# A change to a kernel

A Trainium2 kernel in raw Bass. Each change is traced through the code before it is run; then its result is given, and at the end why.

## The inputs

From the reference program:

~~~python
kernel_name = 'mk_lm_tower_d1_tok_ids1024_r4_229b86'
~~~

The reference program's inputs, by name, type and shape:

~~~text
x: int32 [64, 256]
L0_tok_freq_real_w: float32 [50257, 32]
L0_tok_freq_imag_w: float32 [50257, 32]
L0_tok_mode_weights: float32 [32]
L0_tok_phase_offset: float32 [32]
L0_tok_fte_w: float32 [64, 256]
L0_tok_fte_b: float32 [256]
L0_tok_pos_phases: float32 [1024, 256]
L0_tok_afno_wr: float32 [8, 32, 32, 32]
L0_tok_afno_wi: float32 [8, 32, 32, 32]
L0_tok_ln1_g: float32 [256]
L0_tok_ln1_b: float32 [256]
L0_tok_mlp_w1: float32 [256, 1024]
L0_tok_mlp_b1: float32 [1024]
L0_tok_mlp_w2: float32 [1024, 256]
L0_tok_mlp_b2: float32 [256]
L0_tok_ln2_g: float32 [256]
L0_tok_ln2_b: float32 [256]
L0_attn_Wq: float32 [256, 256]
L0_attn_bq: float32 [256]
L0_attn_Wk: float32 [256, 256]
L0_attn_bk: float32 [256]
L0_attn_Wv: float32 [256, 256]
L0_attn_bv: float32 [256]
L0_attn_q_conv: float32 [256, 4]
L0_attn_k_conv: float32 [256, 4]
L0_attn_v_conv: float32 [256, 4]
L0_attn_Wa: float32 [256, 16]
L0_attn_ba: float32 [16]
L0_attn_Wb: float32 [256, 16]
L0_attn_bb: float32 [16]
L0_attn_Wg: float32 [256, 256]
L0_attn_bg: float32 [256]
L0_attn_gn_scale: float32 [256]
L0_attn_gn_bias: float32 [256]
L0_attn_Wo: float32 [256, 256]
L0_attn_bo: float32 [256]
L0_ffn_ternary_weight: int32 [256, 256]
L0_ffn_bias: float32 [256]
L0_ffn_act_scale: float32 []
~~~

## The kernel

This version passes the check below. Parts that the changes do not touch are left out, as marked.

~~~python
import math
from contextlib import ExitStack
import concourse.bass as bass
import numpy as np
from concourse import mybir
FP32 = mybir.dt.float32
BF16 = mybir.dt.bfloat16
FP16 = mybir.dt.float16
INT32 = mybir.dt.int32
ALU = mybir.AluOpType
ACT = mybir.ActivationFunctionType
AX = mybir.AxisListType
P = 128
SLOTS = 2
# ... lines 15 to 19 left out
def done(n):
    return n + 1 + HEAD_START
def stored_to(n):
    return 16 * (n + 1)
class Steps:
    def __init__(self, eng, sem):
        self.eng, self.sem, self.base, self.n = eng, sem, 0, 0
    def at(self, base):
        self.base, self.n = base, 0
    def __call__(self, ins):
# ... lines 30 to 39 stand in the diff
    for k in range(most):
        turn(k, k)
        if between is not None:
            between(k)
    if rounds > 0:
        with eng.Fori(0, rounds) as i:
            for w in range(unroll):
                turn(i * unroll + most + w, most + w)
    for k in range(most + max(rounds, 0) * unroll, items + most):
        turn(k, k)
class Scope:
# ... lines 51 to 57 left out
    def sb(self, name, shape, dt=FP32):
        return self.ctx.enter_context(self.nc.sbuf_tensor(f"{self.tag}_{name}", shape, dt))
    def ps(self, name, shape, dt=FP32):
        return self.ctx.enter_context(self.nc.psum_tensor(f"{self.tag}_{name}", shape, dt))
    def sem(self, name):
        self.held.append(self.nc.alloc_semaphore(f"{self.tag}_{name}"))
        return self.held[-1]
    def sems(self, name, n=SLOTS):
        return [self.sem(f"{name}{i}") for i in range(n)]
class Halves:
    def __init__(self, s, mixed_sb, dims):
        D, H, NH, H2 = dims["D"], dims["H"], dims["NH"], dims["D"] // P
        HK, NW = H // P, 4 * H2 * D + H2 * 2 * NH
        self.w1 = s.sb("w1", [P, 2, H2, H], FP16)
        self.wp = s.sb("wp", [P, 2, NW], FP16)
# ... lines 73 to 78 stand in the diff
        self.w1_whole = whole[:, 0:H2 * H].rearrange("p (c n) -> p c n", c=H2)
        self.w1_scaled = whole[:, H2 * H:2 * H2 * H]
        self.wp_whole = whole[:, 2 * H2 * H:2 * H2 * H + NW]
ROW_SCALE, WEIGHT_MAX = 1024.0, 16384.0
class Constants:
    def __init__(self, kept, dims):
        B, D = dims["B"], dims["D"]
        H2, NT = D // P, 2 * dims["T"] // P
        at = 0
        def take(words, dt=FP32):
            nonlocal at
            at += words
            view = kept[:, at - words:at]
# ... lines 92 to 98 left out
        self.gn = take(2 * H2).rearrange("p (k c) -> p k c", k=2)
        self.half = take(NT)
# ... lines 101 to 107 stand in the diff
    cols, scale_cols = halves.cols, halves.scale_cols
    w1_whole, w1_scaled, wp_whole = halves.w1_whole, halves.w1_scaled, halves.wp_whole
# ... lines 110 to 117 stand in the diff
        whole_turns = s.sb("whole_turns", [P, TH, D])
        cosp = s.sb("cosp", [P, TH, D])
        sinp = s.sb("sinp", [P, TH, D])
        fte_a = s.sb("fte_a", [F, D])
# ... lines 122 to 128 stand in the diff
        by_sin = s.sb("by_sin", [P, FLY, TH, D])
        x = s.sb("x", [P, FLY, TH, D])
# ... lines 131 to 134 left out
        loaded = s.sem("loaded")
        weights_loaded, w1_by_row, w_step, max_taken, max_turned, diag_ready, max_spread, bias_done, scales_known, w_high = (
            s.sem("weights_loaded"), s.sem("w1_by_row"), s.sem("w_step"), s.sem("max_taken"), s.sem("max_turned"), s.sem("diag_ready"),
# ... lines 138 to 140 left out
        padded = s.sem("padded")
        v_step, a_step = s.sem("v_step"), s.sem("a_step")
# ... lines 143 to 149 stand in the diff
        rows_copied = s.sem("rows_copied")
        projected = s.sem("projected")
# ... lines 152 to 155 left out
        stored = s.sems("stored", FLY)
        matrices_loaded = s.sem("matrices_loaded")
# ... lines 158 to 164 stand in the diff
                sp.dma_start(fte_a[:], d["fte_w"]).then_inc(loaded, 16)
                sp.dma_start(fte_b[0:M, :], d["fte_w"][M:F, :]).then_inc(loaded, 16)
                sp.dma_start(fte_b[M:F, :], d["fte_w"][0:M, :]).then_inc(loaded, 16)
                sp.wait_ge(padded, 1)
                sp.dma_start(weights[F:F + 1, :], d["fte_bias"].rearrange("(a n) -> a n", a=1)).then_inc(loaded, 16)
                for h in range(2):
                    part = slice(h * M, (h + 1) * M)
                    sp.dma_start(col[part, 0:1], d["mode_weights"].rearrange("(n a) -> n a", a=1)).then_inc(loaded, 16)
                    sp.dma_start(col[part, 1:2], d["phase"].rearrange("(n a) -> n a", a=1)).then_inc(loaded, 16)
# ... lines 174 to 179 stand in the diff
                sp.dma_start(wp_whole[:, 4 * H2 * D:NW].rearrange("p (c n) -> p c n", c=H2),
                             d["wab"].rearrange("(c p) n -> p c n", p=P)).then_inc(weights_loaded, 16)
                def store(b, slot):
                    sp.wait_ge(placed, done(b))
                    sp.dma_start(d["residual"][bass.ds(b, 1)].rearrange("a p c n -> p (a c) n"), x[:, slot])\
                        .then_inc(stored[slot], 16)
                with sp.Fori(0, B // FLY) as i:
                    sp.dma_start(afno_sb[:, bass.ds(i * CHUNKS, CHUNKS)],
                                 d["afno"][bass.ds(i * CHUNKS, CHUNKS)].rearrange("c p g r n -> p c g r n"))\
# ... lines 189 to 192 left out
                for slot in range(FLY):
                    sp.wait_ge(stored[slot], stored_to(B // FLY))
            @block.gpsimd
            def _(pool):
                nc.gpsimd.memset(rows_t[F:P], 0.0).then_inc(ones_set, 1)
                pool.wait_ge(ones_set, 1)
# ... lines 199 to 230 stand in the diff
                soft_order = nc.vector.tensor_copy(col[:, 4:5], col[:, 3:4])
                soft_order.then_inc(soft_in, 1)
# ... lines 233 to 267 left out
                prepared = Steps(dve, w_step)
                def take_max(n, op, to, w):
# ... lines 270 to 276 stand in the diff
                        take_max(0, ALU.max, halves.maxes, w1_scaled)
                    elif k == 12:
                        take_max(1, ALU.min, halves.mins, wp_whole)
                    elif k == 15:
                        prepared(nc.vector.tensor_reduce(halves.maxes[:, 1:2], wp_whole, AX.X, ALU.max))
                        prepared(nc.vector.tensor_scalar(halves.mins[:], halves.mins[:], -1.0, None, ALU.mult))
                        nc.vector.tensor_tensor(halves.maxes[:], halves.maxes[:], halves.mins[:], ALU.max).then_inc(max_taken, 1)
                    elif k == 18:
                        dve.wait_ge(max_turned, 1)
                        prepared(nc.vector.tensor_reduce(halves.all_max[:], p_max[0:2, 0:P], AX.X, ALU.max))
                        nc.vector.tensor_scalar(halves.diag[:], ident[0:2, 0:2], halves.all_max[:], None, ALU.mult).then_inc(diag_ready, 1)
                    elif k == 21:
# ... lines 289 to 295 left out
                        nc.vector.tensor_tensor(halves.bias_up[:], p_bias[:, 0:HK], cols[:, 0:HK], ALU.add).then_inc(halves_ready, 1)
# ... lines 297 to 302 left out
                    elif k == 31:
                        dve.wait_ge(w_high, 2)
                        nc.vector.scalar_tensor_tensor(out=halves.wp[:, 1], in0=wp_whole, scalar=scale_cols[:, 2, 1:2],
                                                       in1=halves.wp[:, 0], op0=ALU.mult, op1=ALU.subtract).then_inc(halves_ready, 1)
                turns(dve, [(place, 0)], B, FLY, head=32, between=prepare)
                dve.wait_ge(halves_ready, 3)
            @block.scalar
            def _(act):
# ... lines 311 to 315 left out
                nc.scalar.activation(col[:, 7:8], col[:, 6:7], ACT.Ln).then_inc(soft_ln, 1)
                for n, (out, in_) in enumerate(((col[:, 9:10], col[:, 9:10]), (col[:, 11:12], col[:, 11:12]),
# ... lines 318 to 324 stand in the diff
                def copy_modes(b, slot):
                    act.wait_ge(transformed, done(b))
                    nc.scalar.activation(modes_sb[:, :, :, bass.ds(b, 1)],
                                         p_modes[slot % 2][:, 0:H2 * 3 * M].rearrange("p (h m) -> p h m", h=H2),
# ... lines 329 to 335 stand in the diff
                        last.then_inc(w1_by_row, 1)
                    elif k == 24:
                        act.wait_ge(scales_known, 1)
                        nc.scalar.activation(halves.w1[:, 0].rearrange("p c n -> p (c n)"), w1_scaled, ACT.Copy, scale=scale_cols[:, 2, 0:1])\
# ... lines 340 to 352 stand in the diff
                    pe.wait_ge(gathered[slot], (b - slot) * (16 * TH // FLY) + 16 * TH)
                    pe.wait_ge(rows_copied, done(b - 2))
                    pe.sem_inc(turn_gate, 1)
                    for c in range(TH):
                        last = nc.tensor.transpose(p_rows[slot % 2][0:F, c * P:(c + 1) * P], rows[:, slot, c], ident[:])
                    last.then_inc(rows_turned, 1)
                def project(b, slot):
                    pe.wait_ge(rows_copied, done(b))
                    pe.wait_ge(products, done(b - 2))
                    for c in range(TH):
# ... lines 363 to 365 left out
                def transform(b, slot):
                    pe.wait_ge(placed, done(b))
                    pe.wait_ge(modes_copied, done(b - 2))
                    for h in range(H2):
                        for c in range(TH):
                            last = nc.tensor.matmul(p_modes[slot % 2][:, h * 3 * M:(h + 1) * 3 * M],
                                                    x[:, slot, c, h * P:(h + 1) * P], dft[:, c],
                                                    start=(c == 0), stop=(c == TH - 1))
                    last.then_inc(transformed, 1)
                def prepare(k):
# ... lines 376 to 382 stand in the diff
                        if n == HK - 1:
                            last.then_inc(bias_done, 1)
                    elif k == 17:
                        pe.wait_ge(max_taken, 1)
                        nc.tensor.transpose(p_max[0:2, 0:P], halves.maxes[:], ident[:]).then_inc(max_turned, 1)
                    elif k == 20:
                        pe.wait_ge(diag_ready, 1)
                        nc.tensor.matmul(p_max[:, P:P + 2], halves.ones[:], halves.diag[:], start=True, stop=True).then_inc(max_spread, 1)
                turns(pe, [(turn_rows, 0), (project, 1), (transform, 2)], B, FLY, head=22, between=prepare)
def mix_modes(nc, dims, modes_sb, afno_sb, mixed_sb):
    B, D, M = dims["B"], dims["D"], dims["M"]
    H2, G = D // P, MODES_AT_ONCE
    NG = M // G
    with ExitStack() as ctx:
# ... lines 397 to 402 left out
        with nc.Block() as block:
# ... lines 404 to 419 left out
            def _(dve):
                dve.sem_inc(shrunk, HEAD_START)
                for h in range(H2):
                    with dve.Fori(0, NG // SLOTS) as i:
                        for slot in range(SLOTS):
# ... lines 425 to 430 left out
                            nc.vector.tensor_tensor(
                                mixed_sb[:, h, :, :, bass.ds((i * SLOTS + slot) * G, G)].rearrange("p b r g -> p g r b"),
# ... lines 433 to 435 left out
def layers(nc, d, dims, mixed_sb, halves):
    B, T, D, M, H = dims["B"], dims["T"], dims["D"], dims["M"], dims["H"]
    NH, TB = dims["NH"], dims["TB"]
    H2, NP, HK = D // P, B // 2, H // P
    NT = 2 * T // P
    W = 2 * T
    KC = dims["KC"]
# ... lines 443 to 445 left out
    HALVES = ((0, 0), (0, 1), (1, 0))
# ... lines 447 to 460 stand in the diff
        x2 = s.sb("x2", [P, NT, D])
        x3 = s.sb("x3", [P, SLOTS, NT, D])
        x3b = s.sb("x3b", [P, SLOTS, NT, D])
        x2_halves = s.sb("x2_halves", [P, SLOTS, 2, NT, D], FP16)
        x2t = s.sb("x2t", [P, 2, NT, H2, P], FP16)
# ... lines 466 to 470 left out
        xn_halves = s.sb("xn_halves", [P, SLOTS, 2, NT, D], FP16)
        xnt = s.sb("xnt", [P, 2, NT, H2, P], FP16)
# ... lines 473 to 484 left out
        p_h = [s.ps(f"p_h{i}", [P, 512]) for i in range(2)]
# ... lines 486 to 493 stand in the diff
        inverted, x2_ready = s.sem("inverted"), s.sem("x2_ready")
# ... lines 495 to 504 left out
        h_stored = s.sems("h_stored")
        proj_done, pre_ready, conv_step, conv_done, silu_done = (s.sem("proj_done"), s.sem("pre_ready"),
                                                                 s.sem("conv_step"), s.sem("conv_done"), s.sem("silu_done"))
        gate_ready, ab_ready = s.sem("gate_ready"), s.sem("ab_ready")
# ... lines 509 to 515 stand in the diff
                for sm in (*conv_stored, gate_stored, ab_stored, *h_stored):
# ... lines 517 to 525 stand in the diff
                def turn_x2(i, slot):
                    sp.wait_ge(x2_split, done(i))
# ... lines 528 to 537 left out
                def store_hidden(i, slot):
                    sp.wait_ge(h_out_ready, done(i))
                    sp.dma_start(d["hidden"][bass.ds(i, 1)].rearrange("a p c n -> p (a c) n"), h_out[:, slot])\
                        .then_inc(h_stored[slot], 16)
                def store_gates(i, slot):
                    sp.wait_ge(gate_ready, done(i * H2 + H2 - 1))
                    sp.dma_start(d["gate"][bass.ds(i, 1)].rearrange("a p c t -> p (a c) t"), gate[:]).then_inc(gate_stored, 16)
# ... lines 545 to 548 left out
                def store_qkv(i, slot):
                    for n in range(NQ):
                        kind, hf = n // H2, n % H2
                        sp.wait_ge(silu_done, done(i * NQ + n))
                        for bb in range(1 if isinstance(i, int) and i == NP - 1 else 2):
                            dst = d["qkv"][kind, :, bass.ds(i * 2 + bb, 1), hf * P:(hf + 1) * P, :]
# ... lines 555 to 557 left out
                turns(sp, [(turn_xn, 2), (turn_x2, 0), (store_qkv, 3), (store_gates, 2), (store_hidden, 1)], NP)
                for n in range(NQ):
                    sp.wait_ge(conv_stored[n], stored_to(2 * NP))
                sp.wait_ge(gate_stored, stored_to(NP))
                sp.wait_ge(ab_stored, stored_to(2 * NP))
                for slot in range(SLOTS):
                    sp.wait_ge(h_stored[slot], stored_to(NP // SLOTS))
            @block.gpsimd
            def _(pool):
                for sm in (mix_copied, x3_ready, x3b_ready, h_ready, h_out_ready):
                    pool.sem_inc(sm, HEAD_START)
                for n in range(3):
# ... lines 570 to 576 stand in the diff
                    pool.wait_ge(normed[n], done(i - 1))
                    pool.sem_inc(p_gate, 1)
# ... lines 579 to 582 left out
                    nc.gpsimd.tensor_tensor(q["rstd"][:], q["vare"][:], half[:], ALU.pow).then_inc(rstd_ready[n], 1)
# ... lines 584 to 587 left out
                def copy_modes(i, slot):
                    pool.wait_ge(mix_turned, done(i - SLOTS))
                    pool.sem_inc(p_gate, 1)
                    nc.gpsimd.tensor_copy(mix[:, slot], mixed_sb[:, :, bass.ds(i * 2, 2)].rearrange("p h b r m -> p h (b r m)"))\
# ... lines 592 to 613 left out
                turns(pool, [(third_norm, 3), (copy_modes, 0), (first_scales, 1), (second_scales, 2), (shift_x3, 1), (shift_h, 2),
                             (shift_x3_again, 1), (add_output_bias, 2)], NP)
            @block.vector
            def _(dve):
                for sm in (mix_t_ready, x2_ready, x2_split, xn_split, x3_scaled, x4_ready, h_scaled, conv_done):
                    dve.sem_inc(sm, HEAD_START)
# ... lines 620 to 628 stand in the diff
                    dve.wait_ge(mv_ready[n], done(i - 1))
                    for j in range(NT):
# ... lines 631 to 639 left out
                def front(i, slot):
# ... lines 641 to 652 left out
                def copy_modes_turned(i, slot):
# ... lines 654 to 656 left out
                def low_half(sems, i, slot, x, halves):
                    high, turned, split = sems
                    dve.wait_ge(high, done(i))
                    dve.wait_ge(turned, stored_to(i))
                    nc.vector.scalar_tensor_tensor(out=halves[:, slot, 1], in0=x, scalar=ROW_SCALE, in1=halves[:, slot, 0],
                                                   op0=ALU.mult, op1=ALU.subtract).then_inc(split, 1)
                def split_xn(i, slot):
                    low_half((xn_high, xn_turned, xn_split), i, slot, xn[:, slot], xn_halves)
                def front_scale(i, slot):
# ... lines 666 to 670 left out
                def convolve(i, numbers):
                    for n in numbers:
                        u = i * NQ + n
                        kind, hf = n // H2, n % H2
                        dve.wait_ge(pre_ready, done(u))
                        dve.wait_ge(conv_stored[n], stored_to(i * 2))
                        for k in range(KC):
                            tap = KC - 1 - k
                            w = cols[:, b_conv + n * KC + tap:b_conv + n * KC + tap + 1]
                            src = pre[:, n, :, tap:tap + T]
                            out = taps[:, k % 2] if k < KC - 1 else conv_out[:, n].rearrange("p (b t) -> p b t", t=T)
                            if k == 0:
                                dve.wait_ge(conv_done, done(u - 1))
                                ins = nc.vector.tensor_scalar(out, src, w, None, ALU.mult)
                            else:
                                dve.wait_ge(conv_step, (u * (KC - 1)) + k)
                                ins = nc.vector.scalar_tensor_tensor(out=out, in0=src, scalar=w, in1=taps[:, (k - 1) % 2],
                                                                     op0=ALU.mult, op1=ALU.add)
                            ins.then_inc(conv_done if k == KC - 1 else conv_step, 1)
                def after_mlp(i, slot):
# ... lines 691 to 700 left out
                def scale_h(i, slot):
# ... lines 702 to 705 left out
                def third_stats(i, slot):
                    dve.wait_ge(h_ready, done(i))
                    norm_stats(2, i, h[:, slot])
                def convolve_first(i, slot):
# ... lines 710 to 717 stand in the diff
                    act.sem_inc(sm, HEAD_START)
                up_scale, proj_scale = (scale_cols[:, 3, n:n + 1] for n in range(2))
                def high_half(n, i, slot, x, halves, high, turned):
                    act.wait_ge(normed[n], done(i))
                    act.wait_ge(turned, stored_to(i))
                    nc.scalar.activation(halves[:, slot, 0], x, ACT.Copy, scale=ROW_SCALE).then_inc(high, 1)
# ... lines 724 to 730 left out
                def load_residual(i, slot):
                    act.wait_ge(x2_ready, done(i - SLOTS))
                    act.dma_start(res[:, slot].rearrange("p (b c) n -> p b c n", b=2),
                                  d["residual"][bass.ds(i * 2, 2)].rearrange("b p c n -> p b c n")).then_inc(res_loaded[slot], 16)
# ... lines 735 to 740 left out
                def project_first(i, slot):
                    take_projections(i, range(4))
                def project_rest(i, slot):
                    take_projections(i, range(4, NQ))
                    act.wait_ge(proj_done, done(i * USES + NQ))
                    act.wait_ge(ab_stored, stored_to(i * 2))
# ... lines 747 to 749 left out
                def take_gates(i, slot):
                    act.wait_ge(gate_stored, stored_to(i))
# ... lines 752 to 781 left out
                turns(act, [(load_residual, 0), (mlp, 1), (last_norm, 2), (first_norm, 0), (activate, 3),
                            (project_first, 2), (second_norm, 1), (project_rest, 2), (take_gates, 2)], NP)
            @block.tensor
# ... lines 785 to 793 stand in the diff
                        last = nc.tensor.transpose(p_modes[:, hf * P:(hf + 1) * P], mix[:, slot, hf], ident[:])
                    last.then_inc(mix_turned, 1)
                def inverse(i, slot):
                    pe.wait_ge(mix_t_ready, done(i))
                    pe.wait_ge(x2_ready, done(i - 1))
                    if not isinstance(i, int) or i >= 3:
                        pe.wait_ge(pre_ready, done((i - 3) * NQ + NQ - 1))
                    for bb in range(2):
                        part = slice(bb * 2 * M, (bb + 1) * 2 * M)
                        for c in range(T // P):
                            last = nc.tensor.matmul(p_inv[bb][:, c * D:(c + 1) * D], idft[part, c * P:(c + 1) * P],
                                                    mix_t[part, :], start=True, stop=True)
                    last.then_inc(inverted, 1)
                def mlp_up(i, slot):
                    pe.wait_ge(x2_turned, stored_to(i + SLOTS))
# ... lines 809 to 823 left out
                def mlp_down_first(i, slot):
# ... lines 825 to 828 left out
                def mlp_down_rest(i, slot):
                    mlp_down(i, range(NT // 2, NT)).then_inc(down_done, 1)
                def drained(i, slot):
                    pe.wait_ge(x2_ready, done(i))
                def summed(i, slot):
                    pe.wait_ge(x4_ready, done(i))
                def project(i, uses):
                    pe.wait_ge(xn_turned, stored_to(i + SLOTS))
                    for n in uses:
# ... lines 838 to 844 left out
                        for c in range(H2):
                            if n == NQ:
                                at, width = 4 * H2 * D + c * 2 * NH, 2 * NH
                            else:
                                m = n if n < NQ else n - 1
                                at, width = (m // H2 * H2 + c) * D + (m % H2) * P, P
                            for m, (of_w, of_x) in enumerate(HALVES):
                                last = nc.tensor.matmul(out.rearrange("p (j t) -> p j t", t=P), wp[:, of_w, at:at + width], xnt[:, of_x, :, c],
                                                        start=(c + m == 0), stop=(c == H2 - 1 and m == 2))
                        last.then_inc(proj_done, 1)
                def project_first(i, slot):
# ... lines 856 to 863 stand in the diff
    G, NTB = B * NH // P, T // TB
    GC = G // 2
# ... lines 866 to 870 left out
    with ExitStack() as ctx:
        s = Scope(nc, ctx, "scan")
        ident = s.sb("ident", [P, P])
# ... lines 874 to 879 left out
        half = s.sb("half", [P, G])
# ... lines 881 to 897 left out
        stage = v_scale[:].rearrange("p g t -> p (g t)")
# ... lines 899 to 906 left out
        loaded, cleared = s.sem("loaded"), s.sem("cleared")
        ab_loaded, logits_clipped, ab_opened, ab_mixed, ab_ready = (s.sem("ab_loaded"), s.sem("logits_clipped"), s.sem("ab_opened"),
                                                                s.sem("ab_mixed"), s.sem("ab_ready"))
        k_loaded, v_loaded, q_loaded, group_loaded = s.sems("k_loaded", G), s.sems("v_loaded", G), s.sems("q_loaded", G), s.sem("group_loaded")
        k_squared, q_squared, q_summed, q_rooted, q_inverted = (s.sem("k_squared"), s.sem("q_squared"), s.sem("q_summed"),
                                                                s.sem("q_rooted"), s.sem("q_inverted"))
        squared, summed, rooted, normed = s.sem("squared"), s.sem("summed"), s.sem("rooted"), s.sem("normed")
# ... lines 914 to 924 left out
        o_stored = s.sems("o_stored")
# ... lines 926 to 946 left out
        def tiles(eng, segment, unrolled=False):
# ... lines 948 to 962 left out
        with nc.Block() as block:
            @block.sync
            def _(sp):
# ... lines 966 to 969 left out
                sp.dma_start(half[:], d["half"][:, 0:G]).then_inc(loaded, 16)
                sp.dma_start(ident[:], d["ident"]).then_inc(loaded, 16)
# ... lines 972 to 982 left out
                def store(tb, g, slot):
# ... lines 984 to 986 left out
                    sp.dma_start(dst, o[:, slot, bass.ds(g, 1)].rearrange("p a e t -> p (a e) t")).then_inc(o_stored[slot], 16)
# ... lines 988 to 1019 left out
                sp.dma_start(late.half, d["half"][:, 0:2 * T // P]).then_inc(late_loaded, 16)
                for g in range(G // 2):
                    store(NTB - 1, g, 1)
                for slot in range(SLOTS):
                    sp.wait_ge(o_stored[slot], G * stored_to(NTB // SLOTS))
            @block.gpsimd
            def _(pool):
# ... lines 1027 to 1033 left out
                pool.wait_ge(loaded, 32)
# ... lines 1035 to 1038 left out
                def fold(p, levels):
                    pool.wait_ge(squared, done(p))
                    for level in levels:
# ... lines 1042 to 1048 left out
                        ins.then_inc(summed if rows == 1 else folded, 1)
# ... lines 1050 to 1073 left out
                def outer(x, n, t, slot):
                    pool.wait_ge(u_ready[x], n + 1)
                    for bank in range(2):
                        gs = slice(bank * 2, bank * 2 + 2)
                        us = u[x][:, gs].rearrange("p g (a d) -> p g a d", a=1).broadcast_to([P, 2, DH, DH])
                        at = slice(x * GC + bank * 2, x * GC + bank * 2 + 2)
                        nc.gpsimd.tensor_tensor(uk[x][:, gs], us, over_d(1, slot, at, t), ALU.mult).then_inc(uk_ready[x], 1)
                later = Steps(pool, late_step)
                later.at(2)
                def late_rows(n):
# ... lines 1084 to 1089 left out
                    elif n in (2, 5, 8):
                        later(nc.gpsimd.tensor_copy(row_part, rows))
                        at = (n - 2) // 3 * 32
# ... lines 1093 to 1140 left out
                nc.gpsimd.tensor_tensor(scales[:, 0], tot[:, 5], half[:], ALU.pow).then_inc(t_step, 1)
            @block.scalar
            def _(act):
# ... lines 1144 to 1151 left out
                def square(p, slot, g, to):
                    act.wait_ge(summed, done(p - 1))
# ... lines 1154 to 1157 left out
                def take_root(p, total, root):
                    act.wait_ge(summed, done(p))
                    act.wait_ge(normed, done(p - 1))
                    nc.scalar.activation(root, total, ACT.Sqrt).then_inc(rooted, 1)
                def keep_inv(p, g, slot, inv):
                    act.wait_ge(inverted, done(p))
                    nc.scalar.activation(inv_q[:, slot, bass.ds(g, 1)].rearrange("p a t -> p (a t)"), inv[:, 0], ACT.Copy).then_inc(inv_kept, 1)
# ... lines 1165 to 1217 left out
                act.wait_ge(loaded, 32)
                nc.scalar.activation(tot[:, 5, 0:1], ident[:, 0:1], ACT.Sqrt)
                act.wait_ge(summed, done(G - 1))
# ... lines 1221 to 1234 left out
            def _(dve):
# ... lines 1236 to 1303 left out
                for g in range(G):
                    dve.wait_ge(k_squared, g + 1)
                    nc.vector.tensor_reduce(early[:, 0, g], o[:, 1, g].rearrange("p e t -> p t e"), AX.X, ALU.add).then_inc(summed, 1)
# ... lines 1307 to 1367 left out
            def _(pe):
                pe.sem_inc(o_summed, HEAD_START)
                pe.wait_ge(loaded, 32)
# ... lines 1371 to 1425 left out
def finish(nc, d, dims, late, qs):
    B, T, NH, D = dims["B"], dims["T"], dims["NH"], dims["D"]
    H2, NP, NT, W = D // P, B // 2, 2 * T // P, 2 * T
    QMAX = 127.0
    FLY, LONG = 4, 16
    with ExitStack() as ctx:
        s = Scope(nc, ctx, "fin")
        identb, ones, wo, parts, row_parts, gsc, half = late.identb, late.ones, late.wo, late.parts, late.row_parts, late.gsc, late.half
# ... lines 1434 to 1447 left out
        in_loaded, hid_loaded = s.sems("in_loaded", FLY), s.sems("hid_loaded", LONG)
# ... lines 1449 to 1452 left out
        out_stored = s.sems("out_stored", LONG)
        v_gate, p_gate, a_gate, t_gate = s.sem("v_gate"), s.sem("p_gate"), s.sem("a_gate"), s.sem("t_gate")
        with nc.Block() as block:
            @block.sync
            def _(sp):
                def load(i, long):
# ... lines 1459 to 1464 left out
                    sp.dma_start(gate[:, slot], d["gate"][bass.ds(i, 1)].rearrange("a p c t -> p (a c) t")).then_inc(in_loaded[slot], 16)
                    if not isinstance(i, int) or i >= LONG:
                        sp.wait_ge(out_stored[long], (i - long) * (16 // LONG))
                    sp.dma_start(hid[:, long], d["hidden"][bass.ds(i, 1)].rearrange("a p c n -> p (a c) n")).then_inc(hid_loaded[long], 16)
# ... lines 1469 to 1473 left out
                for long in range(LONG):
                    sp.wait_ge(out_stored[long], 16 * (NP // LONG))
            IN = 16 * (H2 + 1)
            def inputs(eng, i, slot):
                eng.wait_ge(in_loaded[slot], (i - slot) * (IN // FLY) + IN)
# ... lines 1479 to 1612 left out
def layout(inputs):
    x = np.asarray(inputs["x"])
    B, T = x.shape
    tok = {k[len("L0_tok_"):]: np.asarray(v) for k, v in inputs.items() if k.startswith("L0_tok_")}
# ... lines 1617 to 1621 left out
    t, m = np.arange(T)[:, None], np.arange(M)[None, :]
    turn = 2 * np.pi * ((t * m) % T) / T
    dft = np.stack([np.sin(turn), np.cos(turn), -np.sin(turn)], -1).reshape(T, 3 * M) / math.sqrt(T)
    both = np.where(np.arange(M) == 0, 1.0, 2.0)[:, None] / math.sqrt(T)
    idft = np.concatenate([both * np.cos(turn.T), -both * np.sin(turn.T)], 0)
    afno = np.zeros((H2, M, 2, per, bs, per, bs), np.float32)
    for part, w in enumerate((tok["afno_wr"], tok["afno_wi"])):
        w = w.reshape(H2, per, M, bs, bs)
        for n in range(per):
            afno[:, :, part, n, :, n, :] = w[:, n].transpose(0, 1, 3, 2)
# ... lines 1632 to 1638 stand in the diff
        "pos": tok["pos_phases"],
        "table": np.concatenate([tok["freq_real_w"], tok["freq_imag_w"]], 1),
# ... lines 1641 to 1644 left out
        "afno": np.ascontiguousarray(afno),
    }
    attn = {k[len("L0_attn_"):]: np.asarray(v) for k, v in inputs.items() if k.startswith("L0_attn_")}
    H = tok["mlp_w1"].shape[1]
    NH, KC = attn["Wa"].shape[1], attn["q_conv"].shape[1]
    def by_partition(a):
        return a.reshape(-1, P, *a.shape[1:]).swapaxes(0, 1).reshape(P, -1)
    out |= {
        "rows": np.broadcast_to(np.stack([tok["ln1_g"], tok["ln1_b"], tok["mlp_b2"], tok["ln2_g"], tok["ln2_b"], attn["bo"]]),
# ... lines 1654 to 1668 left out
    out |= {
        "spread": np.concatenate([np.tile(spread, (P // NH, 1)), np.repeat(np.eye(P // NH, dtype=np.float32), NH, 0)], 1),
# ... lines 1671 to 1676 left out
    return out, dict(B=B, T=T, D=D, M=M, V=V, H=H, NH=NH, KC=KC, TB=32)
def scratch_shapes(dims):
    B, T, D, NH, TB = (dims[k] for k in ("B", "T", "D", "NH", "TB"))
# ... lines 1680 to 1687 left out
def program(nc, d, dims):
    B, D, M = dims["B"], dims["D"], dims["M"]
# ... lines 1690 to 1692 left out
    with ExitStack() as ctx:
        mixed_sb = Scope(nc, ctx, "mixed").sb("modes", [P, D // P, B, 2, M])
        halves = Halves(Scope(nc, ctx, "halves"), mixed_sb, dims)
# ... lines 1696 to 1707 left out
def kernel(**inputs):
    import concourse.bacc as bacc
    from concourse.bass_utils import run_bass_kernel_spmd
    arrays, dims = layout(inputs)
# ... lines 1712 to 1718 left out
~~~

## The check

Each version is built for the chip and then run in the instruction-level simulator with its race detector on. The run must end, and the outputs must be finite and agree with the reference within bounds. A version can fail by a data race, a semaphore race, a deadlock, NaN or inf, wrong values, a read of memory that it has not written, or a refusal by the build. The simulator fills memory that was never written with NaN and refuses most reads of bytes that still belong to an earlier tile.

## Change 1, to the kernel above

~~~diff
--- before.py
+++ after.py
@@ -30,10 +30,10 @@
         ins.then_inc(self.sem, 1)
         self.n += 1
         self.eng.wait_ge(self.sem, self.base + self.n)
-def turns(eng, stages, items, unroll=SLOTS, head=0, between=None):
+def turns(eng, stages, items, unroll=SLOTS, head=0, between=None, own={}):
     most = max(lag for _, lag in stages) + head
     def turn(k, start):
-        for stage, lag in stages:
+        for stage, lag in (own.get(k, stages) if isinstance(k, int) else stages):
             if not isinstance(k, int) or 0 <= k - lag < items:
                 stage(k - lag, (start - lag) % unroll)
     rounds = (items - most) // unroll
@@ -73,6 +73,7 @@
         self.cols = s.sb("cols", [P, HK + 6 * H2 + 3 * H2 * dims["KC"]])
         self.bias_up = s.sb("bias_up", [P, HK])
         self.scale_cols = s.sb("scale_cols", [P, 4, 2])
+        self.ident, self.idft, self.half = s.sb("ident", [P, P]), s.sb("idft", [P, dims["T"]]), s.sb("half", [P, 2 * dims["T"] // P])
         self.maxes, self.mins = s.sb("maxes", [P, 2]), s.sb("mins", [P, 2])
         self.all_max, self.diag, self.ones = s.sb("all_max", [2, 1]), s.sb("diag", [2, 2]), s.sb("ones", [2, P])
         whole = mixed_sb[:].rearrange("p h b r m -> p (h b r m)")
@@ -101,7 +102,7 @@
 def embed_and_transform(nc, d, dims, modes_sb, afno_sb, halves):
     B, T, D, M = dims["B"], dims["T"], dims["D"], dims["M"]
     TH, H2, F = T // P, D // P, 2 * M
-    FLY = 4
+    FLY, IDS = 4, 4
     HK, NH = dims["H"] // P, dims["NH"]
     NW = 4 * H2 * D + H2 * 2 * NH
     b_norm = HK + 4 * H2 + 3 * H2 * dims["KC"]
@@ -110,8 +111,7 @@
     CHUNKS = H2 * (M // MODES_AT_ONCE) // (B // FLY)
     with ExitStack() as ctx:
         s = Scope(nc, ctx, "emb")
-        ids = s.sb("ids", [P, B * TH], INT32)
-        ident = s.sb("ident", [P, P])
+        ident = halves.ident
         dft = s.sb("dft", [P, TH, 3 * M])
         pos = s.sb("pos", [P, TH, D])
         angle = s.sb("angle", [P, TH, D])
@@ -122,7 +122,7 @@
         fte_b = s.sb("fte_b", [F, D])
         weights = s.sb("weights", [P, D])
         col = s.sb("col", [F, 16])
-        id_slot = s.sb("id_slot", [P, SLOTS, FLY * TH], INT32)
+        id_slot = s.sb("id_slot", [P, IDS, FLY * TH], INT32)
         rows = s.sb("rows", [P, FLY, TH, F])
         rows_t = s.sb("rows_t", [P, FLY, T])
         by_cos = s.sb("by_cos", [P, FLY, TH, D])
@@ -143,7 +143,7 @@
         soft_exp, soft_in, soft_ln = s.sem("soft_exp"), s.sem("soft_in"), s.sem("soft_ln")
         sin_in, sin_done = s.sem("sin_in"), s.sem("sin_done")
         weights_ready = s.sem("weights_ready")
-        ids_copied = s.sem("ids_copied")
+        ids_loaded = s.sems("ids_loaded", IDS)
         gather_gate, turn_gate = s.sem("gather_gate"), s.sem("turn_gate")
         gathered = s.sems("gathered", FLY)
         rows_turned = s.sem("rows_turned")
@@ -158,7 +158,8 @@
         with nc.Block() as block:
             @block.sync
             def _(sp):
-                sp.dma_start(ids[:], d["ids"]).then_inc(loaded, 16)
+                for at in range(IDS - 1):
+                    sp.dma_start(id_slot[:, at], d["ids"][:, at * FLY * TH:(at + 1) * FLY * TH]).then_inc(ids_loaded[at], 16)
                 sp.dma_start(ident[:], d["ident"]).then_inc(loaded, 16)
                 sp.dma_start(dft[:], d["dft"].rearrange("(c p) m -> p c m", p=P)).then_inc(loaded, 16)
                 sp.dma_start(pos[:], d["pos"][0:T, :].rearrange("(c p) n -> p c n", p=P)).then_inc(loaded, 16)
@@ -174,6 +175,8 @@
                 for slot in range(FLY):
                     sp.sem_inc(stored[slot], 16)
                 sp.dma_start(cols[:], d["cols"]).then_inc(weights_loaded, 16)
+                sp.dma_start(halves.idft[:], d["idft"]).then_inc(weights_loaded, 16)
+                sp.dma_start(halves.half[:], d["half"][:, 0:2 * T // P]).then_inc(weights_loaded, 16)
                 sp.dma_start(w1_whole, d["w1"].rearrange("(c p) n -> p c n", p=P)).then_inc(weights_loaded, 16)
                 sp.dma_start(wp_whole[:, 0:4 * H2 * D].rearrange("p (k c n) -> p k c n", k=4, c=H2),
                              d["wp"].rearrange("k (c p) n -> p k c n", p=P)).then_inc(weights_loaded, 16)
@@ -199,32 +202,28 @@
                 nc.gpsimd.memset(rows_t[F:F + 1], 1.0).then_inc(ones_set, 1)
                 pool.wait_ge(ones_set, 2)
                 nc.gpsimd.memset(halves.ones[:], 1.0).then_inc(ones_set, 1)
-                pool.wait_ge(loaded, 12 * 16)
+                pool.wait_ge(loaded, 11 * 16)
                 pool.wait_ge(ones_set, 3)
-                def copy_ids(i, half):
-                    pool.wait_ge(rows_turned, done((i - 1) * FLY - 1))
-                    nc.gpsimd.tensor_copy(id_slot[:, half], ids[:, bass.ds(i * (FLY * TH), FLY * TH)]).then_inc(ids_copied, 1)
-                    pool.wait_ge(ids_copied, i + 1)
-                def gather(b, half, slot):
+                def gather(b, at, slot):
                     pool.wait_ge(rows_turned, done(b - FLY))
                     pool.sem_inc(gather_gate, 1)
                     for c in range(TH):
                         n = slot * TH + c
                         pool.indirect_dma_start(rows[:, slot, c], None, d["table"],
-                                                bass.IndirectOffsetOnAxis(id_slot[:, half, n:n + 1], axis=0))\
+                                                bass.IndirectOffsetOnAxis(id_slot[:, at, n:n + 1], axis=0))\
                             .then_inc(gathered[slot], 16)
-                with pool.Fori(0, B // FLY // SLOTS) as k:
-                    for half in range(SLOTS):
-                        copy_ids(k * SLOTS + half, half)
+                with pool.Fori(0, B // FLY // IDS) as k:
+                    for at in range(IDS):
+                        pool.wait_ge(ids_loaded[at], k * 16 + 16)
                         for slot in range(FLY):
-                            gather((k * SLOTS + half) * FLY + slot, half, slot)
+                            gather((k * IDS + at) * FLY + slot, at, slot)
             @block.vector
             def _(dve):
                 step = Steps(dve, v_step)
                 dve.sem_inc(placed, HEAD_START)
                 dve.sem_inc(products, HEAD_START)
                 nc.vector.memset(weights[F:P], 0.0).then_inc(padded, 1)
-                dve.wait_ge(loaded, 12 * 16)
+                dve.wait_ge(loaded, 11 * 16)
                 step(nc.vector.tensor_scalar(col[:, 2:3], col[:, 0:1], -1.0, None, ALU.mult))
                 step(nc.vector.tensor_tensor(col[:, 3:4], col[:, 0:1], col[:, 2:3], ALU.min))
                 step(nc.vector.tensor_scalar(col[:, 2:3], col[:, 0:1], 0.0, None, ALU.max))
@@ -270,7 +269,7 @@
                     nc.vector.tensor_reduce(to[:, n:n + 1], w, AX.X, op)
                 def prepare(k):
                     if k == 6:
-                        dve.wait_ge(weights_loaded, 4 * 16)
+                        dve.wait_ge(weights_loaded, 6 * 16)
                         dve.wait_ge(w1_by_row, 1)
                         take_max(0, ALU.min, halves.mins, w1_scaled)
                     elif k == 9:
@@ -318,7 +317,13 @@
                                                 (sinp[:], angle[:]), (cosp[:], angle[:]))):
                     act.wait_ge(sin_in, n + 1)
                     nc.scalar.activation(out, in_, ACT.Sin).then_inc(sin_done, 1)
-                def copy_rows(b, slot):
+                def load_ids(b, at):
+                    act.wait_ge(rows_turned, done(b - (IDS - 1) * FLY - 1))
+                    act.dma_start(id_slot[:, at], d["ids"][:, bass.ds(b * TH, FLY * TH)]).then_inc(ids_loaded[at], 16)
+                def copy_rows(b, of_round):
+                    slot = of_round % FLY
+                    if slot == 0:
+                        load_ids(b + (IDS - 1) * FLY, (of_round // FLY + IDS - 1) % IDS)
                     act.wait_ge(rows_turned, done(b))
                     act.wait_ge(projected, done(b - FLY))
                     nc.scalar.activation(rows_t[0:F, slot], p_rows[slot % 2][0:F, 0:T], ACT.Copy).then_inc(rows_copied, 1)
@@ -329,7 +334,7 @@
                                          ACT.Copy).then_inc(modes_copied, 1)
                 def prepare(k):
                     if k == 3:
-                        act.wait_ge(weights_loaded, 4 * 16)
+                        act.wait_ge(weights_loaded, 6 * 16)
                         for c in range(H2):
                             by_row = w1_scaled.rearrange("p (c n) -> p c n", c=H2)[:, c]
                             last = nc.scalar.activation(by_row, w1_whole[:, c], ACT.Copy, scale=cols[:, b_norm + c:b_norm + c + 1])
@@ -340,13 +345,15 @@
                             .then_inc(w_high, 1)
                     elif k == 28:
                         nc.scalar.activation(halves.wp[:, 0], wp_whole, ACT.Copy, scale=scale_cols[:, 2, 1:2]).then_inc(w_high, 1)
-                turns(act, [(copy_rows, 0), (copy_modes, 2)], B, FLY, head=30, between=prepare)
+                turns(act, [(copy_rows, 0), (copy_modes, 2)], B, FLY * IDS, head=30, between=prepare)
+                for at in range(IDS):
+                    act.wait_ge(ids_loaded[at], stored_to(B // FLY // IDS - (at == IDS - 1)))
             @block.tensor
             def _(pe):
                 pe.sem_inc(rows_turned, HEAD_START)
                 pe.sem_inc(projected, HEAD_START)
                 pe.sem_inc(transformed, HEAD_START)
-                pe.wait_ge(loaded, 12 * 16)
+                pe.wait_ge(loaded, 11 * 16)
                 pe.wait_ge(ones_set, 3)
                 pe.wait_ge(weights_ready, 1)
                 def turn_rows(b, slot):
@@ -376,7 +383,7 @@
                     if 4 <= k < 4 + HK:
                         n = k - 4
                         if n == 0:
-                            pe.wait_ge(weights_loaded, 4 * 16)
+                            pe.wait_ge(weights_loaded, 6 * 16)
                         for c in range(H2):
                             last = nc.tensor.matmul(p_bias[:, n:n + 1], w1_whole[:, c, n * P:(n + 1) * P],
                                                     cols[:, b_norm + H2 + c:b_norm + H2 + c + 1], start=(c == 0), stop=(c == H2 - 1))
@@ -447,14 +454,11 @@
     USES = NQ + H2 + 1
     with ExitStack() as ctx:
         s = Scope(nc, ctx, "lay")
-        ident = s.sb("ident", [P, P])
-        ident16 = s.sb("ident16", [P, P], FP16)
-        idft = s.sb("idft", [P, T])
+        ident, idft, half = halves.ident, halves.idft, halves.half
         rows = s.sb("rows", [P, 6, D])
         w2 = s.sb("w2", [P, HK, D])
         w1, wp, cols, bias_up, scale_cols = halves.w1, halves.wp, halves.cols, halves.bias_up, halves.scale_cols
         bab = s.sb("bab", [2 * NH, 1])
-        half = s.sb("half", [P, NT])
         res = s.sb("res", [P, SLOTS, NT, D])
         mix = s.sb("mix", [P, SLOTS, H2, P])
         mix_t = s.sb("mix_t", [P, D])
@@ -486,8 +490,7 @@
         p_y = [s.ps(f"p_y{i}", [P, 512]) for i in range(2)]
         p_proj = p_inv + p_z + p_inv + p_z + p_y[0:1]
         p_modes = p_y[1]
-        loaded, set_up = s.sem("loaded"), s.sem("set_up")
-        ident_ready = s.sem("ident_ready")
+        set_up = s.sem("set_up")
         x2_high, x2_split, xn_high, xn_split = s.sem("x2_high"), s.sem("x2_split"), s.sem("xn_high"), s.sem("xn_split")
         res_loaded = s.sems("res_loaded")
         mix_copied, mix_turned, mix_t_ready = s.sem("mix_copied"), s.sem("mix_turned"), s.sem("mix_t_ready")
@@ -509,7 +512,6 @@
         conv_stored, gate_stored, ab_stored = s.sems("conv_stored", NQ), s.sem("gate_stored"), s.sem("ab_stored")
         v_gate, p_gate, s_gate = s.sem("v_gate"), s.sem("p_gate"), s.sem("s_gate")
         rows_loaded, w2_loaded = s.sem("rows_loaded"), s.sem("w2_loaded")
-        n_loads = 3
         with nc.Block() as block:
             @block.sync
             def _(sp):
@@ -517,9 +519,6 @@
                     sp.sem_inc(sm, 16)
                 for sm in (x2_turned, xn_turned):
                     sp.sem_inc(sm, 16 * SLOTS)
-                sp.dma_start(ident[:], d["ident"]).then_inc(loaded, 16)
-                sp.dma_start(idft[:], d["idft"]).then_inc(loaded, 16)
-                sp.dma_start(half[:], d["half"][:, 0:NT]).then_inc(loaded, 16)
                 sp.dma_start(rows[:], d["rows"]).then_inc(rows_loaded, 16)
                 sp.dma_start(bab[:], d["bab"]).then_inc(rows_loaded, 16)
                 sp.dma_start(w2[:], d["w2"].rearrange("(c p) n -> p c n", p=P)).then_inc(w2_loaded, 16)
@@ -570,7 +569,6 @@
                     for sm in (vare_ready[n], rstd_ready[n], shift_ready[n]):
                         pool.sem_inc(sm, HEAD_START)
                 nc.gpsimd.memset(pre[:, :, :, 0:KC - 1], 0.0).then_inc(set_up, 1)
-                pool.wait_ge(loaded, 16 * n_loads)
                 def norm_scales(n, i):
                     q = norms[n]
                     pool.wait_ge(mv_ready[n], done(i))
@@ -620,9 +618,7 @@
                 for n in range(3):
                     for sm in (stats_done[n], mv_ready[n]):
                         dve.sem_inc(sm, HEAD_START)
-                dve.wait_ge(loaded, 16 * n_loads)
                 dve.wait_ge(set_up, 1)
-                nc.vector.tensor_copy(ident16[:], ident[:]).then_inc(ident_ready, 1)
                 def norm_stats(n, i, src):
                     q = norms[n]
                     dve.wait_ge(shift_ready[n], done(i - 1))
@@ -710,8 +706,17 @@
                     convolve(i, range(3))
                 def convolve_rest(i, slot):
                     convolve(i, range(3, NQ))
+                def convolve_two(i, slot):
+                    convolve(i, range(2))
+                def convolve_third(i, slot):
+                    convolve(i, range(2, 3))
+                own = {1: [(copy_modes_turned, 0), (front, 0), (front_scale, 0), (after_mlp, 1), (copy_modes_turned, -1), (scale_h, 1)],
+                       2: [(third_stats, 2), (front, 0), (split_xn, 2), (after_mlp, 1), (front_scale, 0), (scale_h, 1)],
+                       NP: [(third_stats, 2), (convolve_first, 3), (split_xn, 2), (convolve_rest, 3), (after_mlp, 1),
+                            (convolve_two, 2), (scale_h, 1), (convolve_third, 2)],
+                       NP + 1: [(third_stats, 2), (split_xn, 2), (convolve_rest, 3)]}
                 turns(dve, [(copy_modes_turned, 0), (third_stats, 2), (front, 0), (convolve_first, 3), (split_xn, 2),
-                            (convolve_rest, 3), (after_mlp, 1), (front_scale, 0), (scale_h, 1)], NP)
+                            (convolve_rest, 3), (after_mlp, 1), (front_scale, 0), (scale_h, 1)], NP, own=own)
             @block.scalar
             def _(act):
                 for sm in (x2_high, xn_high, gelu_done, pre_ready, silu_done, gate_ready, ab_ready, *normed):
@@ -785,9 +790,6 @@
             def _(pe):
                 for sm in (mix_turned, inverted, up_done, down_done, proj_done):
                     pe.sem_inc(sm, HEAD_START)
-                pe.wait_ge(loaded, 16 * n_loads)
-                pe.wait_ge(set_up, 1)
-                pe.wait_ge(ident_ready, 1)
                 def turn_modes(i, slot):
                     pe.wait_ge(mix_copied, done(i))
                     for hf in range(H2):
@@ -856,8 +858,10 @@
                     project(i, range(NQ))
                 def project_rest(i, slot):
                     project(i, range(NQ, USES))
+                own = {3: [(mlp_up, 2), (inverse, 1), (mlp_down_first, 2), (mlp_down_rest, 2), (drained, 1),
+                           (project_first, 3), (summed, 2), (turn_modes, 0), (project_rest, 3)]}
                 turns(pe, [(inverse, 1), (mlp_up, 2), (mlp_down_first, 2), (mlp_down_rest, 2), (drained, 1),
-                           (project_first, 3), (summed, 2), (turn_modes, 0), (project_rest, 3)], NP)
+                           (project_first, 3), (summed, 2), (turn_modes, 0), (project_rest, 3)], NP, head=1, own=own)
 def delta_scan(nc, d, dims, kept, qs):
     B, T, NH, TB, D = dims["B"], dims["T"], dims["NH"], dims["TB"], dims["D"]
     DH = D // NH
@@ -1632,7 +1636,7 @@
     G = MODES_AT_ONCE
     afno = afno.reshape(H2 * M // G, G, 2, P, P).transpose(0, 3, 1, 2, 4)
     out = {
-        "ids": np.ascontiguousarray(x.astype(np.int32).reshape(B * (T // P), P).T),
+        "ids": np.pad(x.astype(np.int32).reshape(B * (T // P), P).T, ((0, 0), (0, 3 * 4 * (T // P)))),
         "ident": np.eye(P, dtype=np.float32),
         "dft": dft.astype(np.float32),
         "idft": np.concatenate([idft, idft], 0).astype(np.float32),
~~~

### Trace

**Step 1. The hunks in order.**
- `turns` gains `own`, a per-`k` stage list used only when `k` is an int.
- `Halves` gains `ident`, `idft`, `half` in SBUF.
- Embed: `FLY, IDS = 4, 4`. `ids` goes, `id_slot` grows from 2 slots to 4, and `ids_copied` becomes `ids_loaded[4]`.
- Sync loads slots 0..2, and `idft` and `half` on `weights_loaded`.
- Pool's id copy goes, and `loaded` waits fall from 12 to 11. `weights_loaded` waits rise from 4 to 6 on DVE, ACT and PE.
- ACT gets `load_ids`, unroll 16 and four closing waits.
- Layers: local `ident`, `ident16`, `idft`, `half`, `loaded`, `ident_ready` and their waits go.
- DVE gets `own` at 1, 2, NP, NP+1. PE gets `own` at 3 and `head=1`.
- Layout: `ids` is padded by 3*4*(T/P) columns.

**Step 2. Counts on `loaded` and `weights_loaded`.** The remaining `loaded` DMAs are ident, dft, pos, fte_a, fte_b twice, the bias row and four `col` loads: 3+1+2+1+4 = 11. `weights_loaded` gets cols, idft, half, w1, wp, wab: 6. Both constants agree.

**Step 3. Which ids sit in which slot?** ACT at item b with `slot == 0` calls `load_ids(b + 12, (of_round // 4 + 3) % 4)`. At b=0 group 3 goes to slot 3; at b=4, group 4 to slot 0; at b=16, `of_round` is 0 again and group 7 goes to slot 3. The register loop starts at 32+w, and (32+w)%16 = w, so parity holds there too. `of_round % FLY` restores the old slot for `rows_t`; `copy_modes` uses only `slot % 2`, unchanged by a modulus of 16. Pool reads group 4k+at from slot `at`, the same mapping.

**Step 4. Can a load overwrite ids still in use?** `load_ids` waits `done(b - 13)` with b already raised by 12, so it waits for item b-1 to be turned. For b=4 that is items 0..3, the whole of group 0, the previous user of slot 0. PE turns an item only after `gathered[slot]` reaches its full count, so those gathers have read their indices. The Trainium skill's page on DMA says only the full increment shows that a transfer has landed; that is what PE waits for. At b=0 the target is `done(-1)`, met by PE's `sem_inc(rows_turned, HEAD_START)`. No overwrite is possible.

**Step 5. Semaphore values of `ids_loaded`.** Pool waits 16k+16. Slot 0 gets sync's 16 for k=0, then ACT's load of group 4 for k=1. That second DMA is issued only after group 0's gathers, hence after Pool's first wait, so two increments are never in flight together on one semaphore. Totals: slots 0..2 get 1 + B/16 loads, slot 3 gets B/16. The closing waits are `stored_to(B/16)` = 16(B/16+1), and `stored_to(B/16 - 1)` for slot 3. They match.

**Step 6. Are the last loads in bounds?** The final b is B-4, so groups up to B/4+2 are loaded: three groups past the end, 12*TH columns. The pad is 3*4*(T//P) columns, exact. No gather uses them. `np.pad` may keep the transposed memory order; how arrays are handed over is on left-out lines, but the logical values are right.

**Step 7. Moved constants.** Does Pool read `half` in layers with no wait of its own? DVE, ACT and PE wait for 96 on `weights_loaded` inside the embed block, and DVE does so before that block ends; `mix_modes` has another block between. `cols` already crosses on the same path. `ident` is covered by PE's `loaded` wait. `d["idft"]` is stacked twice, 4M = 128 rows, matching `[P, T]`. The removed `set_up` wait on PE guarded `pre`, which the printed PE code never reads; DVE keeps its wait. Any reader of `ident16` would be on left-out lines; none is printed. Layers shrink in space; embed trades ids and ident away.

**Step 8. DVE at k=1 and 2: are all stages run once?** At k=1, `(copy_modes_turned, -1)` runs item 2 with slot (1+1)%2 = 0, and the list at k=2 omits lag 0 of it. Items 0..2 are then done once each, and k=3 resumes with 3. The other stages are all present.

**Step 9. Does the early `copy_modes_turned(2)` deadlock?** Its body is left out; by its role it needs `mix_turned` for 2 and `mix_t` free. PE at k=2 runs inverse(1), the MLP of 0, drained(1), summed(0), turn_modes(2). Summed(0) needs `x4_ready` from after_mlp(0), which precedes the early copy on DVE; drained(1) needs front(1), also earlier. Pool's copy_modes(2) is first in its k=2. inverse(1) has finished, since front(1) uses its result. Front_scale(1) now comes before after_mlp(0): ACT's first_norm(1) follows mlp(0), which needs only mlp_up(0), so after_mlp(0) is not on that path in the printed order. No cycle appears.

**Step 10. PE at k=3.** New order: mlp_up(1), inverse(2), mlp_down(1). Could mlp_down overwrite `p_y[1]`, which is `p_modes`, before DVE copies item 2? inverse(2) still precedes it and waits `mix_t_ready, done(2)`. mlp_up(1) needs `x2_turned` for 1, fed by DVE's k=1 work; ACT's mlp(1) needs nothing from DVE k=2. DVE front(2) waits for inverse(2), behind mlp_up(1), which completes. With `head=1`, k=3 is an int and the loop starts at 4, so inverse(3) keeps its `pre_ready` wait, and slots keep parity. The extra tail trip has no items.

**Step 11. DVE at the end.** At NP: all of convolve(NP-3), after_mlp(NP-1), pieces 0,1 of NP-2, scale_h(NP-1), piece 2. At NP+1 the rest of NP-2; at NP+2 the default runs NP-1. Thus u stays consecutive, and `conv_step` targets `u*(KC-1)+k` hold. Pieces 0,1 of NP-2 need PE's project_first(NP-2), which follows mlp_down(NP-1) and comes before summed; ACT's project_first(NP-2), which precedes second_norm(NP-1); and `conv_stored` for NP-3, which sync issues at k=NP before store_hidden(NP-1). None needs scale_h(NP-1). scale_h then needs second_norm(NP-1), after ACT's first four pieces, all freed by convolve(NP-3). split_xn(NP-1) moves ahead of convolve_rest, and ACT's last_norm(NP-1) precedes activate(NP-2), so that order runs. The int tail starts at or before NP, so both keys are reached.

**Step 12. Weighing.** No printed line yields a fault. The riskiest new access is ACT's DMA into `id_slot` while gathers read; `act.wait_ge(rows_turned, done(b - (IDS - 1) * FLY - 1))` closes it. The remaining doubt is a cycle through left-out bodies such as `front_scale`. The forecast is a pass.

Verdict before the run: it passes the check (chance of passing: 83 in 100).

### Result

The version passed the check. It also gave the right result on a Trainium2 chip.

## Why change 1 passed

A near version deadlocked:

~~~text
DeadlockException: Deadlock detected!
simulate(): machine quiescent with 41 timeline(s) still parked — deadlock:
  core 0 I-2020: parked on SemWait { wait: SyncWait { sync_type: semaphore, id: 104, ant_name: Some("lay_xn_split"), wait_mode: sem_ge_imm, wait_value: Some(9), wait_reg: None }, receive_overhead_ns: 0 }
  core 0 I-2544: parked on SemWait { wait: SyncWait { sync_type: semaphore, id: 139, ant_name: Some("lay_h_scaled"), wait_mode: sem_ge_reg, wait_value: None, wait_reg: Some("Pool_tmp_2505") }, receive_overhead_ns: 35 }
[cut]
~~~

From that version to this one:

~~~diff
--- before.py
+++ after.py
@@ -712,5 +712,5 @@
                     convolve(i, range(2, 3))
                 own = {1: [(copy_modes_turned, 0), (front, 0), (front_scale, 0), (after_mlp, 1), (copy_modes_turned, -1), (scale_h, 1)],
-                       2: [(third_stats, 2), (front, 0), (after_mlp, 1), (front_scale, 0), (scale_h, 1)],
+                       2: [(third_stats, 2), (front, 0), (split_xn, 2), (after_mlp, 1), (front_scale, 0), (scale_h, 1)],
                        NP: [(third_stats, 2), (convolve_first, 3), (split_xn, 2), (convolve_rest, 3), (after_mlp, 1),
                             (convolve_two, 2), (scale_h, 1), (convolve_third, 2)],
~~~

`own.get(k, stages)` replaces DVE's whole list for that trip, so each special list must repeat every stage whose item is in range, unless another trip runs that stage for that item. This rule comes from the code.

At k=2 the item with lag 2 is 0, so `(third_stats, 2)` and `(split_xn, 2)` are both due. `convolve_first` and `convolve_rest`, at lag 3, are not. The line that keeps this right is `2: [(third_stats, 2), (front, 0), (split_xn, 2), (after_mlp, 1), (front_scale, 0), (scale_h, 1)]`.

The near version omits only that `split_xn`. `low_half` increments `xn_split` once per item, so item 0's increment is never made. The next one would come at k=3, after `scale_h(1)`. By the printed orders that likely closes a cycle: `scale_h(1)` needs ACT's `second_norm(1)`, ACT runs that after `project_first(0)`, and PE's `project` of item 0 waits on `xn_turned`, which sync's `turn_xn(0)` feeds. In the message, I-2020 is parked on `lay_xn_split` at the fixed value 9. It is likely sync's `turn_xn` for item 0, at k=2, a trip with a plain int `k`; its body is left out. I-2544, parked on `lay_h_scaled` through a Pool register, is likely a consequence.

At the other end, NP splits item NP-2 and NP+1 splits item NP-1. Convolutions finish NP-3, then NP-2, and trip NP+2 takes NP-1 by the default list. No item is lost or repeated.

The trace in hindsight. Step 8 decided it, though it only says "The other stages are all present" without naming `split_xn` or its lag; the recount bears it out. Step 11 has one false detail: "split_xn(NP-1) moves ahead of convolve_rest". It already stood ahead in the default list; what moved was `convolve_first` of NP-2, now done at trip NP as `convolve_two` and `convolve_third`. The counts of 11 and 6, the `ids_loaded` totals, the pad and PE's loop start of 4 recount correctly. Step 9 argued from the role of the left-out `copy_modes_turned`, `front` and `front_scale`; the run settles its deadlock doubt, and also step 7's doubt about unseen readers of `ident16`. The chip result is stated separately and was right.

To carry over. When a change gives single trips of a software pipeline their own stage lists, list for each trip every stage whose `k - lag` is in range and that no other trip runs for that item, and check that each item meets each stage once, in item order; one omitted stage that increments a semaphore leaves it short.
